# A change to a kernel

A Trainium2 kernel in Tile for eight cores. Each change is traced through the code before it is run; then its result is given, and at the end why.

## The reference

~~~python
import numpy as np
import jax
import jax.numpy as jnp
def _softmax(x, axis=-1):
    return jax.nn.softmax(x, axis=axis)
def _gelu(x):
    return jax.nn.gelu(x, approximate=True)
def _silu(x):
    return jax.nn.silu(x)
def _sigmoid(x):
    return jax.nn.sigmoid(x)
def _layernorm(x, axis=-1, eps=1e-05):
    m = jnp.mean(x, axis=axis, keepdims=True)
    v = jnp.var(x, axis=axis, keepdims=True)
    return (x - m) / jnp.sqrt(v + eps)
def _scatter_add(tgt, idx, src, axis=0):
    return tgt.at[idx].add(src)
def _segment_sum(src, seg, n):
    return jax.ops.segment_sum(src, seg, n)
kernel_name = 'mk_xattn_seq_d1_seqx_r4_17b4b7'
def setup_float32(seed: int=0):
    np.random.seed(seed)
    _w = jnp.asarray
    def _rec_inputs():
        import jax
        import jax.numpy as jnp
        _rk = jax.random.key(0)
        x = -0.000719 + 1.001 * jax.random.normal(jax.random.fold_in(_rk, 1), (8, 512, 320), jnp.float32)
        _lenS = 512 - jax.random.randint(jax.random.fold_in(_rk, 7), (8,), 0, max(1, 512 // 4) + 1, jnp.int32)
        _lenS2 = 512 - jax.random.randint(jax.random.fold_in(_rk, 8), (8,), 0, max(1, 512 // 4) + 1, jnp.int32)
        _ctx_2048P = jax.random.normal(jax.random.fold_in(_rk, 11), (8, 16, 512), jnp.float32)
        _ctx_2048c = jax.random.dirichlet(jax.random.fold_in(_rk, 511), 0.3 * jnp.ones((16,), jnp.float32), (8, 512))
        _ctx_2048t = jnp.einsum('bsk,bkd->bsd', _ctx_2048c, _ctx_2048P)
        _ctx_2048t = _ctx_2048t * jax.lax.rsqrt(jnp.mean(jnp.square(_ctx_2048t)) + 1e-12) * 0.953939
        ctx_2048 = 0.00257118 + 0.99863 * (_ctx_2048t + 0.3 * jax.random.normal(jax.random.fold_in(_rk, 611), (8, 512, 512), jnp.float32))
        fside_S_0 = jax.random.uniform(jax.random.fold_in(_rk, 12), (512,), jnp.float32, 0.0, 0.999706)
        return (x, ctx_2048, fside_S_0)
    x, ctx_2048, fside_S_0 = _rec_inputs()
    def _L0_xattn_setup():
        import jax, jax.numpy as jnp
        import numpy as np
        HEADS = 20
        NUM_TOKENS = 4
        IP_SCALE = 1.0
        SEM_SCALE = 0.5
        RESCALE = 1.0
        EPS = 1e-12
        def _l2norm(x, axis=-1):
            n = jnp.sqrt(jnp.sum(x * x, axis=axis, keepdims=True))
            return x / jnp.maximum(n, EPS)
        key = jax.random.key(0)
        ks = jax.random.split(key, 10)
        B, S, C = (2, 256, 320)
        T, E = (81, 512)
        inp = {'hidden_states': jax.random.normal(ks[0], (B, S, C), jnp.float32), 'encoder_hidden_states': jax.random.normal(ks[1], (B, T, E), jnp.float32), 'spatial_mask': jax.random.uniform(ks[2], (S,), jnp.float32), 'W_q': jax.random.normal(ks[3], (C, C), jnp.float32) * C ** (-0.5), 'W_k': jax.random.normal(ks[4], (E, C), jnp.float32) * E ** (-0.5), 'W_v': jax.random.normal(ks[5], (E, C), jnp.float32) * E ** (-0.5), 'W_k_ip': jax.random.normal(ks[6], (E, C), jnp.float32) * E ** (-0.5), 'W_v_ip': jax.random.normal(ks[7], (E, C), jnp.float32) * E ** (-0.5), 'W_out': jax.random.normal(ks[8], (C, C), jnp.float32) * C ** (-0.5), 'b_out': jnp.zeros((C,), jnp.float32)}
        return inp
    _L0_xattn_all = _L0_xattn_setup()
    _L0_xattn_in = {k: v for k, v in _L0_xattn_all.items() if k in ('W_q', 'W_k', 'W_v', 'W_k_ip', 'W_v_ip', 'W_out', 'b_out')}
    del _L0_xattn_all
    return {'x': x, 'ctx_2048': ctx_2048, 'fside_S_0': fside_S_0, 'L0_xattn_W_q': _L0_xattn_in['W_q'], 'L0_xattn_W_k': _L0_xattn_in['W_k'], 'L0_xattn_W_v': _L0_xattn_in['W_v'], 'L0_xattn_W_k_ip': _L0_xattn_in['W_k_ip'], 'L0_xattn_W_v_ip': _L0_xattn_in['W_v_ip'], 'L0_xattn_W_out': _L0_xattn_in['W_out'], 'L0_xattn_b_out': _L0_xattn_in['b_out']}
def reference_float32(x, ctx_2048, fside_S_0, L0_xattn_W_q, L0_xattn_W_k, L0_xattn_W_v, L0_xattn_W_k_ip, L0_xattn_W_v_ip, L0_xattn_W_out, L0_xattn_b_out):
    import jax
    import jax.numpy as jnp
    def _L0_xattn_ref(hidden_states, encoder_hidden_states, spatial_mask, W_q, W_k, W_v, W_k_ip, W_v_ip, W_out, b_out):
        import jax, jax.numpy as jnp
        import numpy as np
        HEADS = 20
        NUM_TOKENS = 4
        IP_SCALE = 1.0
        SEM_SCALE = 0.5
        RESCALE = 1.0
        EPS = 1e-12
        def _l2norm(x, axis=-1):
            n = jnp.sqrt(jnp.sum(x * x, axis=axis, keepdims=True))
            return x / jnp.maximum(n, EPS)
        B, S, C = hidden_states.shape
        H = HEADS
        Dh = C // H
        attn_scale = Dh ** (-0.5)
        residual = hidden_states
        text_ehs = encoder_hidden_states[:, :-NUM_TOKENS]
        ip_ehs = encoder_hidden_states[:, -NUM_TOKENS:]
        def heads(x):
            return x.reshape(B, -1, H, Dh).transpose(0, 2, 1, 3)
        q = heads(hidden_states @ W_q)
        k_t = heads(text_ehs @ W_k)
        v_t = heads(text_ehs @ W_v)
        scores_t = jnp.einsum('bhsd,bhtd->bhst', q, k_t) * attn_scale
        probs_t = jax.nn.softmax(scores_t, axis=-1)
        text_out = jnp.einsum('bhst,bhtd->bhsd', probs_t, v_t)
        text_out = text_out.transpose(0, 2, 1, 3).reshape(B, S, C)
        k_ip = heads(ip_ehs @ W_k_ip)
        v_ip = heads(ip_ehs @ W_v_ip)
        attn_scores = jnp.einsum('bhsd,bhnd->bhsn', q, k_ip) * attn_scale
        qsem = jnp.einsum('bhst,bte->bhse', probs_t, text_ehs)
        qsem = _l2norm(qsem)
        ip_n = _l2norm(ip_ehs)
        sem = jnp.einsum('bhse,bne->bhsn', qsem, ip_n)
        sem = jax.lax.stop_gradient(sem)
        fused = attn_scores + SEM_SCALE * sem
        probs_ip = jax.nn.softmax(fused, axis=-1)
        probs_ip = probs_ip * spatial_mask[None, None, :, None]
        ip_out = jnp.einsum('bhsn,bhnd->bhsd', probs_ip, v_ip)
        ip_out = ip_out.transpose(0, 2, 1, 3).reshape(B, S, C)
        out = text_out + IP_SCALE * ip_out
        out = out @ W_out + b_out
        out = out + residual
        return out / RESCALE
    x = _L0_xattn_ref(x, ctx_2048, fside_S_0, L0_xattn_W_q, L0_xattn_W_k, L0_xattn_W_v, L0_xattn_W_k_ip, L0_xattn_W_v_ip, L0_xattn_W_out, L0_xattn_b_out)
    return x
_drawn_inputs = setup_float32
def setup_float32(seed=0):
    import zlib
    import numpy as np
    out = dict(_drawn_inputs(seed))
    spreads = {'L0_xattn_b_out': (0.0, 0.1)}
    factors = {}
    for name, (base, spread) in spreads.items():
        noise = np.random.default_rng([zlib.crc32(name.encode()), seed]).standard_normal(out[name].shape)
        drawn = base * np.exp(spread * noise) if base else spread * noise
        out[name] = jnp.asarray(drawn.astype(out[name].dtype))
    for name, factor in factors.items():
        out[name] = (out[name] * factor).astype(out[name].dtype)
    return out
def setup_inputs():
    return {k: jnp.asarray(v).astype(jnp.bfloat16) for k, v in setup_float32(0).items()}
def reference(**inputs):
    out = reference_float32(**{k: v.astype(jnp.float32) for k, v in inputs.items()})
    return jax.tree.map(lambda v: v.astype(jnp.bfloat16), out)
~~~

## The kernel

This version passes the check below.

~~~python
import numpy as np
import ml_dtypes
import concourse.bass as bass
from concourse import mybir
from concourse.masks import make_identity
from contextlib import ExitStack
from concourse.libnrt import PhysicalAddress, get_dma_mask_from_physical, logical_to_physical_core_id
F32 = mybir.dt.float32
BF = mybir.dt.bfloat16
I32 = mybir.dt.int32
ACT = mybir.ActivationFunctionType
ALU = mybir.AluOpType
AX = mybir.AxisListType
ENG = mybir.EngineType
HEADS = [0, 2, 4, 6, 1, 3, 5, 7, 8, 10, 12, 14, 9, 11, 13, 15, 16, 18, 17, 19]
BLK = [0, 0, 1, 1, 2]
SLOT = [h if h < 8 else (h + 4 if h < 16 else h - 8) for h in range(20)]
QORD = [0, 1, 4, 2, 3]
WCH = [0, 2, 1]
TK = [128, 128, 128, 124]
NU = 20
GUARD_STEP = 5
GROUPS = {1: (0,), 2: (1,), 3: (2,), 5: (3, 4), 7: (5, 6), 10: (7, 8, 9), 12: (10, 11), 15: (12, 13, 14), 18: (15, 16, 17)}
BOUND2 = 120.0 ** 2
FULLSUM = (7, 8, 10, 12, 13, 15, 16)
RCAP = 1e12 / 2.0 ** 10
def input_shard_spec():
    return {
        "x": (("core_a", "core_b", "hbm"), None, None),
        "ctx_2048": (("core_a", "core_b", "hbm"), None, None),
    }
def _const():
    ind = np.zeros((128, 32), np.float32)
    mq = np.zeros((128, 5, 20), np.float32)
    mv = np.zeros((128, 3, 32), np.float32)
    par = np.zeros((128, 5), np.float32)
    one = np.zeros((128, 5), np.float32)
    for p in range(128):
        ind[p, p // 32] = 1.0
        for blk in range(3):
            c = blk * 128 + (p if blk < 2 else p % 64)
            if blk < 2 or p < 64:
                sl = SLOT[c // 16]
                mv[p, blk, 16 + sl if sl < 12 else sl - 12] = 1
        g, odd = p // 32, (p // 16) % 2
        for quad in range(5):
            want = quad % 2 if quad < 4 else (0 if g < 2 else 1)
            par[p, quad] = 1.0 if odd == want else 0.0
            if odd == want:
                mq[p, quad, SLOT[HEADS[quad * 4 + g]]] = 1
            one[p, quad] = 1.0 if (odd != want and p % 16 == 0) else 0.0
    f = np.concatenate([mq.reshape(128, 100), mv.reshape(128, 96), par, one], 1)
    return ind.astype(ml_dtypes.bfloat16), f.astype(np.float32)
def kernel(tc, ins, outs):
    nc = tc.nc
    with ExitStack() as st:
        _body(tc, nc, ins, outs[0], st)
def _body(tc, nc, ins, out, st):
    x, ctx, fs = ins["x"], ins["ctx_2048"], ins["fside_S_0"]
    Wq, Wk, Wv = ins["L0_xattn_W_q"], ins["L0_xattn_W_k"], ins["L0_xattn_W_v"]
    Wki, Wvi = ins["L0_xattn_W_k_ip"], ins["L0_xattn_W_v_ip"]
    Wo, bo = ins["L0_xattn_W_out"], ins["L0_xattn_b_out"]
    b_np, f_np = _const()
    b_d = nc.inline_tensor(b_np, name="c_ident")
    f_d = nc.inline_tensor(f_np, name="c_masks")
    PS = bass.MemoryType.PSUM
    pe, dve, act, pool = nc.tensor, nc.vector, nc.scalar, nc.gpsimd
    cst = st.enter_context(tc.tile_pool(name="cst", bufs=1))
    wk = st.enter_context(tc.tile_pool(name="wk", bufs=3))
    fw = st.enter_context(tc.tile_pool(name="fw", bufs=2))
    def ct(shape, dt, name):
        return cst.tile(shape, dt, name=name)
    ctx_sb = ct([128, 4, 512], BF, "ctx_sb")
    x_sb = ct([128, 4, 384], BF, "x_sb")
    wq_sb = ct([128, 3, 384], BF, "wq_sb")
    wk_sb = ct([128, 4, 384], BF, "wk_sb")
    wvg_sb = ct([128, 4, 324], BF, "wvg_sb")
    wki_sb = ct([128, 4, 384], BF, "wki_sb")
    wvi_sb = ct([128, 4, 384], BF, "wvi_sb")
    wf_sb = ct([128, 4, 320], BF, "wf_sb")
    fs_sb = ct([128, 4], BF, "fs_sb")
    ind = ct([128, 32], BF, "ind")
    ident = ct([128, 128], BF, "ident")[:]
    fm = ct([128, 206], F32, "fm")
    ctxT = ct([128, 4, 512], BF, "ctxT")
    xT = ct([128, 3, 512], BF, "xT")
    qM = ct([128, 4, 5, 128], BF, "qM")
    kM = ct([128, 5, 512], BF, "kM")
    sq = ct([128, 2, 5, 512], BF, "sq")
    R = ct([128, 20, 128], BF, "R")
    W = ct([128, 5, 128], BF, "W")
    M = ct([128, 4, 512], BF, "M")
    VG = ct([128, 4, 20, 32], BF, "VG")
    E21 = ct([128, 32], BF, "E21")
    ones = ct([128, 128], BF, "ones")
    warm = ct([128, 512], BF, "warm")
    kbd = ct([128, 5, 20, 4], BF, "kbd")
    vbd = ct([128, 3, 32, 4], BF, "vbd")
    ipkv = ct([128, 2, 3, 4], F32, "ipkv")
    ipsq = ct([128, 4, 4], BF, "ipsq")
    ipr = ct([128, 4], F32, "ipr")
    fs32 = ct([128, 4], F32, "fs32")
    gm = ct([128, 8], F32, "gm")
    gm4 = ct([128, 1], BF, "gm4")
    okb = ct([128, 2], BF, "okb")
    cnt = ct([1, 4], F32, "cnt")
    flag = ct([1, 1], I32, "flag")
    zp = ct([128, 4, 512], BF, "zprev")
    Fs = [ct([128, 512], BF, "F%d" % i) for i in range(2)]
    def r4(w):
        return w.rearrange("(k p) c -> p k c", p=128)
    sy, sc_ = nc.sync, nc.scalar
    act.preload_act_table_set("natural_log_exp_and_others")
    for tb in range(4):
        sy.dma_start(ctx_sb[:, tb, :], ctx[0, tb * 128:(tb + 1) * 128, :])
    make_identity(nc, ident)
    pool.dma_start(fm[:], f_d[:, :])
    pool.dma_start(ind[:], b_d[:, :])
    sy.dma_start(x_sb[:, :, 0:320], r4(x[0]))
    sy.dma_start(wk_sb[:, :, 0:320], r4(Wk[:, :]))
    sy.dma_start(wq_sb[:, 0:2, 0:320], r4(Wq[0:256, :]))
    sy.dma_start(wq_sb[0:64, 2, 0:320], Wq[256:320, :])
    sy.dma_start(wvg_sb[:, :, 0:320], r4(Wv[:, :]))
    dve.memset(warm[:], 0.0)
    pool.memset(x_sb[:, :, 320:384], 0.0)
    pool.memset(wq_sb[64:128, 2, 0:320], 0.0)
    pool.memset(ones[:], 1.0)
    pool.memset(E21[:], 0.0)
    pool.memset(E21[:, 21:22], 1.0)
    pool.memset(VG[:, :, :, 21:32], 0.0)
    pool.memset(VG[:, :, :, 16:17], 1.0)
    pool.memset(wf_sb[:, 1, :], 0.0)
    pool.memset(wf_sb[:, 3, :], 0.0)
    pool.memset(W[:], 0.0)
    Wr = W[:].rearrange("p q (g r) -> p q g r", g=4)
    for quad in range(5):
        for want, gs in (((quad % 2, slice(0, 4)),) if quad < 4 else ((0, slice(0, 2)), (1, slice(2, 4)))):
            r = 16 * (1 - want)
            pool.memset(Wr[:, quad, gs, r:r + 1], -1.0)
    pool.memset(zp[:], 0.0)
    pool.memset(gm[:], 0.0)
    pool.memset(gm4[:], 0.0)
    evb = [ct([128, 8, 320], BF, "ev%d" % i) for i in range(2)]
    for F in Fs:
        pool.memset(F[:, 240:256], 0.0)
        pool.memset(F[:, 240:241], 1.0)
        pool.memset(F[:, 416:512], 0.0)
    sy.dma_start(wki_sb[:, :, 0:320], r4(Wki[:, :]))
    sy.dma_start(wvi_sb[:, :, 0:320], r4(Wvi[:, :]))
    sy.dma_start(wf_sb[:, 0, :], Wo[0:128, :])
    sy.dma_start(wf_sb[:, 2, :], Wo[128:256, :])
    sy.dma_start(wf_sb[0:64, 1, :], Wo[256:320, :])
    sy.dma_start(wf_sb[112:113, 1, :], bo[:].rearrange("(o c) -> o c", o=1))
    sy.dma_start(fs_sb[:], fs[:].rearrange("(k p) -> p k", p=128))
    for w in (wk_sb, wq_sb, wki_sb, wvi_sb):
        pool.tensor_copy(w[:, :, 320:384], w[:, :, 256:320])
    yp = st.enter_context(tc.tile_pool(name="yp", bufs=3, space=PS))
    op = st.enter_context(tc.tile_pool(name="op", bufs=1, space=PS))
    evs = [0]
    def evac(o, i):
        evs[0] += 1
        (dve.tensor_copy if evs[0] % 2 else act.copy)(o, i)
    def k_mm(blk, t):
        for kc in range(4):
            pe.matmul(t[:], wk_sb[:, kc, blk * 128:(blk + 1) * 128], ctxT[:, kc, :], start=kc == 0, stop=kc == 3)
    def q_mm(blk, t):
        for kc in range(3):
            pe.matmul(t[:], wq_sb[:, kc, blk * 128:(blk + 1) * 128], xT[:, kc, :], start=kc == 0, stop=kc == 2)
    def k_of(blk, t, engs, mm=True):
        if mm:
            k_mm(blk, t)
        for q, e in zip([q for q in range(5) if BLK[q] == blk], engs):
            p, o = fm[:, 196 + q:197 + q], fm[:, 201 + q:202 + q]
            if e is dve:
                dve.tensor_scalar(kM[:, q, :], t[:], p, o, ALU.mult, ALU.add)
            else:
                act.activation(kM[:, q, :], t[:], ACT.Identity, bias=o, scale=p)
            pool.tensor_tensor(sq[:, 0, q, :], kM[:, q, :], kM[:, q, :], ALU.mult)
    def q_of(blk, t, engs):
        q_mm(blk, t)
        tv = t[:].rearrange("p (b s) -> p b s", b=4)
        for q, e in zip([q for q in range(5) if BLK[q] == blk], engs):
            p = fm[:, 196 + q:197 + q]
            if e is dve:
                dve.tensor_scalar(qM[:, :, q, :], tv, p, None, ALU.mult)
            else:
                act.mul(qM[:, :, q, :], tv, p)
            sv = sq[:, 1, q, :].rearrange("p (b s) -> p b s", b=4)
            pool.tensor_tensor(sv, qM[:, :, q, :], qM[:, :, q, :], ALU.mult)
    def ytile(shape, dt=F32):
        return yp.tile(shape, dt, name="y", tag="y")
    def gram(j):
        n = 128 * (j + 1)
        t = ytile([128, 512])
        for ec in range(4):
            pe.matmul(t[:, :n], ctxT[:, ec, j * 128:(j + 1) * 128], ctxT[:, ec, 0:n], start=ec == 0, stop=ec == 3)
        def diag():
            (act.copy if j == 1 else dve.tensor_copy)(M[:, j, n - 128:n], t[:, n - 128:n])
        def off():
            if j:
                act.mul(M[:, j, 0:n - 128], t[:, 0:n - 128], 2.0)
        return diag, off
    def ipnorm_a():
        dve.tensor_tensor(ipsq[:], ctxT[:, :, 508:512], ctxT[:, :, 508:512], ALU.mult)
        dve.tensor_copy(wvg_sb[:, :, 320:324], ctxT[:, :, 508:512])
    def ipnorm_b():
        t = ytile([128, 4])
        for ec in range(4):
            pe.matmul(t[:], ones[:], ipsq[:, ec, :], start=ec == 0, stop=ec == 3)
        dve.tensor_scalar(ipr[:], t[:], 1e-24, float(2.0 ** 20), ALU.max, ALU.mult)
    def ipnorm_c():
        act.activation(ipr[:], ipr[:], ACT.Ln)
        act.activation(ipr[:], ipr[:], ACT.Exp, scale=-0.5)
    def ipnorm_d():
        dve.tensor_scalar(ipr[:], ipr[:], float(2.0 ** 21), None, ALU.mult)
    def vg(tb):
        t = ytile([128, 324]) if tb else op.tile([128, 324], F32, name="O", tag="O")
        for ec in range(4):
            pe.matmul(t[:], ctxT[:, ec, tb * 128:(tb + 1) * 128], wvg_sb[:, ec, :], start=ec == 0, stop=ec == 3)
        act.copy(VG[:, tb, 0:16, 0:16].rearrange("p (b a g) d -> p b a g d", b=2, a=2),
                 t[:, 0:256].rearrange("p (b g a d) -> p b a g d", b=2, g=4, a=2))
        act.copy(VG[:, tb, 16:20, 0:16].rearrange("p (a g) d -> p a g d", a=2),
                 t[:, 256:320].rearrange("p (g a d) -> p a g d", g=2, a=2))
        dve.tensor_tensor(VG[:, tb, :, 17:21], t[:, 320:324].unsqueeze(1).broadcast_to([128, 20, 4]),
                          ipr[:].unsqueeze(1).broadcast_to([128, 20, 4]), ALU.mult)
    def ipw_a():
        dve.tensor_copy(fs32[:], fs_sb[:])
        t = ytile([128, 2, 3, 4])
        for z, w in enumerate((wki_sb, wvi_sb)):
            for blk in range(3):
                for ec in range(4):
                    pe.matmul(t[:, z, blk, :], w[:, ec, blk * 128:blk * 128 + 128], ctxT[:, ec, 508:512],
                              start=ec == 0, stop=ec == 3)
        act.copy(ipkv[:], t[:])
        for z, blk in enumerate(BLK):
            pool.tensor_tensor(kbd[:, z, :, :], fm[:, z * 20:z * 20 + 20].unsqueeze(2).broadcast_to([128, 20, 4]),
                               ipkv[:, 0, blk, :].unsqueeze(1).broadcast_to([128, 20, 4]), ALU.mult)
        for blk in range(3):
            off = 100 + blk * 32
            pool.tensor_tensor(vbd[:, blk, :, :], fm[:, off:off + 32].unsqueeze(2).broadcast_to([128, 32, 4]),
                               ipkv[:, 1, blk, :].unsqueeze(1).broadcast_to([128, 32, 4]), ALU.mult)
    def ipw_b():
        t = ytile([128, 320])
        for kc in range(3):
            pe.matmul(t[:], vbd[:, kc, :, :].rearrange("p u n -> p (u n)"), wf_sb[:, WCH[kc], :], start=kc == 0, stop=kc == 2)
        act.copy(wf_sb[0:32, 3, :], t[0:32, :])
        act.copy(wf_sb[64:112, 1, :], t[64:112, :])
    P, Z = {}, {}
    def stiles():
        return [sp.tile([128, 2, 512], F32, name="S%d" % i, tag="S%d" % i) for i in range(2)]
    def scores_at(kq_, qq_, pt):
        S = stiles()
        for tb in range(4):
            for g in range(4):
                pe.matmul(S[g // 2][:, g % 2, tb * 128:(tb + 1) * 128], kq_(32 * g, tb), qq_(32 * g),
                          start=True, stop=True, tile_position=(32 * g, 0))
        for hf in range(2):
            act.activation(pt[:, 2 * hf:2 * hf + 2, :, :].rearrange("p g t s -> p g (t s)"), S[hf][:], ACT.Exp, scale=0.25)
    def sq_of(u):
        return u // 5, QORD[u % 5]
    def scores(u):
        sb, quad = sq_of(u)
        if u not in P:
            P[u] = wk.tile([128, 4, 4, 128], BF, name="P", tag="P", bufs=6)
        scores_at(lambda r, tb: kM[r:r + 32, quad, tb * 128:(tb + 1) * 128], lambda r: qM[r:r + 32, sb, quad, :], P[u])
    def Y_at(p, z, i, cs=((0, 4),), via_act=False, dst=None):
        m = TK[i]
        for c, e in cs:
            w = e - c
            y = dst if dst is not None else ytile([128, w, 128])
            for j in range(i, 4):
                k = TK[j]
                pe.matmul(y[:m, :, :], M[:k, j, i * 128:i * 128 + m], p[:k, c:e, j, :], start=j == i, stop=j == 3)
            zv = z[:m, i, :].rearrange("p (g s) -> p g s", g=4)[:, c:e, :]
            if via_act:
                ysb = fw.tile([128, w, 128], BF, name="ysb", tag="ysb")
                act.copy(ysb[:m, :, :], y[:m, :, :])
                pool.tensor_tensor(zv, ysb[:m, :, :], p[:m, c:e, i, :], ALU.mult)
            else:
                dve.tensor_tensor(zv, y[:m, :, :], p[:m, c:e, i, :], ALU.mult)
    def zadd(z, a, b, e):
        m = TK[b]
        e.tensor_tensor(z[:m, a, :], z[:m, a, :], z[:m, b, :], ALU.add)
    def Y(u, i, *args, **kw):
        if u not in Z:
            Z[u] = wk.tile([128, 4, 512], BF, name="Z", tag="Z", bufs=5)
        Y_at(P[u], Z[u], i, *args, **kw)
    def outp_mm(o, p, z, v, zs):
        for j in range(4):
            k = TK[j]
            for g in range(4):
                pe.matmul(o[32 * g:32 * g + 32, :], v(k, j, g), p[:k, g, j, :],
                          start=j == 0, stop=False, tile_position=(0, 32 * g))
        for j in zs:
            for g in range(4):
                pe.matmul(o[32 * g:32 * g + 32, :], E21[:TK[j], :], z[:TK[j], j, g * 128:(g + 1) * 128],
                          start=False, stop=j == zs[-1], tile_position=(0, 32 * g))
    def outp_at(p, z, v, r, zs):
        o = op.tile([128, 128], F32, name="O", tag="O")
        outp_mm(o, p, z, v, zs)
        act.copy(r, o[:])
    def rix(sb, quad):
        if sb == 0:
            return QORD.index(quad)
        return sb * 5 + (quad if sb < 3 else QORD.index(quad))
    def outp(us):
        n = len(us)
        o = op.tile([128, n, 128], F32, name="O", tag="O")
        lo = min(rix(*sq_of(u)) for u in us)
        for u in us:
            sb, quad = sq_of(u)
            outp_mm(o[:, rix(sb, quad) - lo, :], P[u], Z[u], lambda k, j, g: VG[:k, j, quad * 4 + g, :], (0, 2, 3) if u in (1, 2) else (0,) if u in FULLSUM else (0, 2))
        act.copy(R[:, lo:lo + n, :], o[:])
    fin = {}
    U4 = "p (u n) -> p u n"
    def bc(a, n):
        return a.unsqueeze(2).broadcast_to([128, a.shape[1], n])
    def fin0(sb):
        d = fin[sb] = {}
        n = d["n"] = 20 if sb < 3 else 12
        t = ytile([128, 20, 32], BF) if sb < 3 else op.tile([128, 20, 32], BF, name="O", tag="O")
        for quad in QORD if sb < 3 else QORD[0:3]:
            b, a = divmod(quad, 2)
            if quad < 4:
                dst = t[:, b * 12:b * 12 + 8, :].rearrange("p (g a) r -> p a g r", a=2)[:, a]
            else:
                dst = t[:, 8:12, :].rearrange("p (g a) r -> p a g r", a=2)
            pe.transpose(dst, R[:, rix(sb, quad), :], ident)
        T = d["T"] = fw.tile([128, 20, 32], BF, name="Tt", tag="Tt")
        act.copy(T[:, 0:n, :], t[:, 0:n, :])
        d["sc"] = fw.tile([128, 8, 20], F32, name="sc", tag="sc")
        d["big"] = fw.tile([128, 4, 20, 4], F32, name="big", tag="big")
    def fin0b(sb, i=None):
        d = fin[sb]
        i = ytile([128, 80])[:] if i is None else i
        for quad in range(5):
            pe.matmul(i, qM[:, sb, quad, :], kbd[:, quad, :, :].rearrange("p u n -> p (u n)"),
                      start=quad == 0, stop=quad == 4)
        ips = d["ips"] = fw.tile([128, 80], F32, name="ips", tag="ips")
        act.copy(ips[:], i)
    def sl(sb):
        d = fin[sb]
        n = d["n"]
        return d, n, [d["sc"][:, i, 0:n] for i in range(8)], [d["big"][:, i, 0:n, :] for i in range(4)]
    def fin1(sb):
        d, n, (rden, n2, r, w, mx, sm, rs, rd2), _ = sl(sb)
        T, F = d["T"], Fs[sb % 2]
        dve.reciprocal(rden, T[:, 0:n, 16])
        dve.scalar_tensor_tensor(rd2, rden, float(2.0 ** 20), rden, ALU.mult, ALU.mult)
        dve.scalar_tensor_tensor(n2, T[:, 0:n, 21], 1e-30, rd2, ALU.max, ALU.mult)
        pool.tensor_tensor(F[:, 0:192].rearrange(U4, u=12), T[:, 0:12, 0:16], bc(rden[:, 0:12], 16), ALU.mult)
        if n > 12:
            pool.tensor_tensor(F[:, 256:384].rearrange(U4, u=8), T[:, 12:20, 0:16], bc(rden[:, 12:20], 16), ALU.mult)
    def fin1b(sb):
        d, n, (rden, n2, r, w, mx, sm, rs, rd2), _ = sl(sb)
        act.activation(r, n2, ACT.Ln)
        act.activation(r, r, ACT.Exp, scale=-0.5)
    def fin2(sb):
        fin2x(sb, dve)
        fin2y(sb)
    def fin2x(sb, e):
        d, n, (rden, n2, r, w, mx, sm, rs, rd2), (sem, f1, ee, _) = sl(sb)
        if e is dve:
            dve.scalar_tensor_tensor(w, r, RCAP, rden, ALU.min, ALU.mult)
        else:
            e.tensor_scalar(w, r, RCAP, None, ALU.min)
            e.tensor_tensor(w, w, rden, ALU.mult)
        e.tensor_tensor(sem, d["T"][:, 0:n, 17:21], bc(w, 4), ALU.mult)
        e.tensor_scalar(sem, sem, 2.0, -2.0, ALU.min, ALU.max)
        e.tensor_tensor(f1, sem, d["ips"][:, 0:4 * n].rearrange(U4, u=n), ALU.add)
    def fin2y(sb):
        d, n, (rden, n2, r, w, mx, sm, rs, rd2), (sem, f1, ee, _) = sl(sb)
        dve.tensor_reduce(mx, f1, AX.X, ALU.max)
        dve.tensor_tensor(f1, f1, bc(mx, 4), ALU.subtract)
    def fin2b(sb):
        d, n, (rden, n2, r, w, mx, sm, rs, rd2), (sem, f1, ee, _) = sl(sb)
        act.activation(ee, f1, ACT.Exp, scale=0.25)
    def fin3(sb):
        fin3x(sb)
        fin3y(sb)
    def fin3x(sb):
        fin3s(sb)
        fin3r(sb)
    def fin3s(sb):
        d, n, (rden, n2, r, w, mx, sm, rs, rd2), (sem, f1, ee, pr) = sl(sb)
        dve.tensor_reduce(sm, ee, AX.X, ALU.add)
    def fin3r(sb):
        d, n, (rden, n2, r, w, mx, sm, rs, rd2), _ = sl(sb)
        dve.reciprocal(rs, sm)
    def fin3y(sb, e=None):
        d, n, (rden, n2, r, w, mx, sm, rs, rd2), (sem, f1, ee, pr) = sl(sb)
        F = Fs[sb % 2]
        parts = [(F[:, 192:240], 0, 12), (F[:, 384:416], 12, 20)][:1 if n == 12 else 2]
        if e is pool:
            pool.tensor_scalar(rs, rs, fs32[:, sb:sb + 1], None, ALU.mult)
        for f, a, b in parts:
            f = f.rearrange(U4, u=b - a)
            if e is pool:
                pool.tensor_tensor(f, ee[:, a:b, :], bc(rs[:, a:b], 4), ALU.mult)
            else:
                dve.scalar_tensor_tensor(f, ee[:, a:b, :], fs32[:, sb:sb + 1], bc(rs[:, a:b], 4), ALU.mult, ALU.mult)
    def fin4(sb, chunks=(0, 1, 2, 3)):
        F = Fs[sb % 2]
        t = ytile([128, 4, 128], BF)
        for i, c in enumerate(chunks):
            pe.transpose(t[:, i, :], F[:, c * 128:(c + 1) * 128], ident)
        FT = fw.tile([128, 4, 128], BF, name="FT", tag="FT")
        act.copy(FT[:, 0:len(chunks), :], t[:, 0:len(chunks), :])
        return FT
    def outmm(o, FT, chunks, start, stop):
        for i, c in enumerate(chunks):
            pe.matmul(o, FT[:, i, :], wf_sb[:, c, :], start=start and i == 0, stop=stop and i == len(chunks) - 1)
    def addx(o, sb):
        for kc in range(3):
            w = 128 if kc < 2 else 64
            pe.matmul(o[:, kc * 128:kc * 128 + w], xT[:, kc, sb * 128:(sb + 1) * 128], ident[:, 0:w], start=False, stop=False)
    def fin5(sb):
        o = ytile([128, 320])[:]
        mine = fw.tile([128, 320], BF, name="mine", tag="mine")
        outmm(o, fin[sb]["FT"], range(4), True, True)
        dve.tensor_tensor(mine[:], o, x_sb[:, sb, 0:320], ALU.add)
        send(sb, mine)
    def fin5a(sb):
        o = fin[sb]["o"] = ytile([128, 320])[:]
        outmm(o, fin[sb]["FT"], (0, 1, 2), True, False)
        addx(o, sb)
        pe.matmul(o, fin[sb]["FT"][:, 3, :], wf_sb[:, 3, :], start=False, stop=True)
    def fin5b(cc, sb, o):
        mine = fw.tile([128, 320], BF, name="mine", tag="mine")
        act.copy(mine[:], o)
        send_to_root(cc, sb, mine)
    def send(sb, mine):
        ev = evb[sb]
        with tc.collective(replica_groups=[list(range(8))], shared_outs=[ev[:]], sems=1) as cc:
            (recv,) = cc.sems
            inc = cc.remote_dma_broadcast_einops(ev[:], mine[:], remote_sem=recv, repeat="R p f -> S p R f")
            cc.wait_inc(recv, inc, acquire=[ev[:]])
        nc.sync.dma_start(out[:, sb * 128:(sb + 1) * 128, :].rearrange("r p c -> p r c"), ev[:])
    def send_to_root(cc, sb, mine):
        ev = evb[sb - 2]
        for arm in tc.SwitchCoreId([ENG.Pool]):
            gather(cc, cc.sems[sb - 2], arm, ev, mine)
        rows = out[:, sb * 128:(sb + 1) * 128, :].rearrange("r p c -> p r c")
        nc.sync.dma_start(rows[:, 0, :], mine[:])
        nc.sync.dma_start(rows[:, 1:8, :], ev[:, 1:8, :])
    def gather(cc, recv, arm, ev, mine):
        rank, node = arm.logical % 8, arm.node_id_4
        first = arm.logical - rank
        phys = [logical_to_physical_core_id(first + r, node) for r in range(8)]
        to = PhysicalAddress.from_phys(phys[0], node_id=node)
        masks = [get_dma_mask_from_physical(c, phys[0]) for c in phys]
        if rank:
            cc.remote_dma(ev[:, rank, :], mine[:], remote_sem=recv, pid=to.pnc, routing_id=to.rid, dma_engine_mask=masks[rank])
        else:
            cc.wait_entry_barrier(synchronizes=[ev[:]])
            cc.wait_inc(recv, sum(m.bit_count() for m in masks[1:]), acquire=[ev[:]])
    def keep_warm(n):
        t = ytile([128, 512])
        for _ in range(n):
            pe.matmul(t[:], warm[:, 0:128], warm[:], start=True, stop=True)
    def last():
        a, b = NU - 2, NU - 1
        F = Fs[1]
        def tv(u):
            return t4.rearrange("p (g a) r -> p a g r", a=2)[:, 0 if u == a else 1]
        def pv(u):
            for g in range(4):
                for j in range(4):
                    k = TK[j]
                    pe.matmul(tv(u)[:, g, 0:21], P[u][:k, g, j, :], VG[:k, j, sq_of(u)[1] * 4 + g, 0:21],
                              start=u == a and g == 0 and j == 0, stop=u == b and g == 3 and j == 3)
        def zr(u, j):
            k = TK[j]
            for g in range(4):
                h = 2 * g + (0 if u == a else 1)
                pe.matmul(tz[:, h:h + 1], Z[u][:k, j, g * 128:(g + 1) * 128], ones[:k, 0:1],
                          start=u == a and j == 0 and g == 0, stop=u == b and j == 0 and g == 3)
        scores(b)
        fin2(2)
        Y(a, 0)
        outp(GROUPS[a])
        fin2b(2)
        b0, b1 = stiles()
        t4 = b0[:, 0, 0:256].rearrange("p (h r) -> p h r", h=8)
        o = b1[:, 0, 0:320]
        Y(a, 1)
        fin3x(2)
        fin0(3)
        tz = op.tile([128, 8], F32, name="O", tag="O")
        Y(a, 2)
        fin3y(2, pool)
        Y(a, 3, via_act=True)
        fin0b(3, b0[:, 1, 0:80])
        fin1(3)
        fin1b(3)
        Y(b, 3, dst=b1[:, 1, :].rearrange("p (g s) -> p g s", g=4))
        Y(b, 2)
        fin2x(3, pool)
        with tc.collective(replica_groups=[list(range(8))], shared_outs=[e[:] for e in evb], sems=2,
                           alternate_barrier_sems=True) as cc:
            rest(a, b, F, b1, t4, o, tz, pv, zr, cc)
    def rest(a, b, F, b1, t4, o, tz, pv, zr, cc):
        pv(a)
        Y(b, 1)
        for j in range(4):
            zr(a, j)
        Y(b, 0, ((0, 2),), dst=b1[:, 1, 0:256].rearrange("p (g s) -> p g s", g=2))
        pv(b)
        l = fw.tile([128, 8, 8], F32, name="l", tag="l")
        lb = fw.tile([128, 4, 8, 4], F32, name="lb", tag="lb")
        rden, rd2, n2, r, mx, sm, rs = [l[:, i, :] for i in range(7)]
        g2, sem, f1, ee = [lb[:, i] for i in range(4)]
        dve.reciprocal(rden, t4[:, :, 16])
        Y(b, 0, ((2, 4),))
        dve.scalar_tensor_tensor(rd2, rden, float(2.0 ** 20), rden, ALU.mult, ALU.mult)
        dve.tensor_tensor(g2, t4[:, :, 17:21], bc(rden, 4), ALU.mult)
        fin[2]["FT"] = fin4(2)
        zr(b, 3)
        zr(b, 2)
        zr(b, 1)
        zr(b, 0)
        dve.scalar_tensor_tensor(n2, tz[:], 1e-30, rd2, ALU.max, ALU.mult)
        act.activation(r, n2, ACT.Ln)
        act.activation(r, r, ACT.Exp, scale=-0.5)
        fin2y(3)
        fin2b(3)
        fin5a(2)
        dve.tensor_tensor(F[:, 256:384].rearrange(U4, u=8), t4[:, :, 0:16], bc(rden, 16), ALU.mult)
        dve.scalar_tensor_tensor(sem, bc(r, 4), RCAP, g2, ALU.min, ALU.mult)
        fin3s(3)
        dve.tensor_scalar(sem, sem, 2.0, -2.0, ALU.min, ALU.max)
        fin3r(3)
        dve.tensor_tensor(f1, sem, fin[3]["ips"][:, 48:80].rearrange(U4, u=8), ALU.add)
        dve.tensor_reduce(mx, f1, AX.X, ALU.max)
        dve.tensor_tensor(f1, f1, bc(mx, 4), ALU.subtract)
        fin3y(3)
        FT = fin4(3, (2, 0))
        fin5b(cc, 2, fin[2]["o"])
        keep_warm(1)
        outmm(o, FT, (2, 0), True, False)
        act.activation(ee, f1, ACT.Exp, scale=0.25)
        addx(o, 3)
        FT = fin4(3, (1,))
        keep_warm(1)
        outmm(o, FT, (1,), False, False)
        dve.tensor_reduce(sm, ee, AX.X, ALU.add)
        dve.reciprocal(rs, sm)
        dve.scalar_tensor_tensor(F[:, 384:416].rearrange(U4, u=8), ee, fs32[:, 3:4], bc(rs, 4), ALU.mult, ALU.mult)
        FT = fin4(3, (3,))
        outmm(o, FT, (3,), False, True)
        fin5b(cc, 3, o)
    def guard_norms(z):
        t = ytile([128, 512])
        for g in range(4):
            pe.matmul(t[32 * g:32 * g + 32, :], ind[:], sq[:, z, g, :], start=True, stop=True, tile_position=(0, 32 * g))
        dve.tensor_reduce(gm[:, z:z + 1], t[:], AX.X, ALU.max)
    def guard_norms4():
        t = ytile([128, 512])
        for z in range(2):
            pe.matmul(t[32 * z:32 * z + 32, :], ind[:], sq[:, z, 4, :], start=True, stop=True, tile_position=(0, 32 * z))
        dve.tensor_reduce(gm4[0:64, 0:1], t[0:64, :], AX.X, ALU.max)
    def guard_ok():
        t = op.tile([128, 2], F32, name="O", tag="O")
        for z in range(2):
            pe.matmul(t[0:32, z:z + 1], ident[:, 32 * z:32 * z + 32], gm4[:], start=True, stop=True, tile_position=(0, 0))
        dve.tensor_copy(gm[0:32, 2:4], t[0:32, :])
        for z in range(2):
            dve.tensor_tensor(gm[:, 4 + z:5 + z], gm[:, 2 * z:2 * z + 1], gm[:, 2 * z + 1:2 * z + 2], ALU.mult)
        dve.tensor_scalar(okb[:], gm[:, 4:6], BOUND2, None, ALU.is_le)
    def guard_flag():
        t = op.tile([32, 2], F32, name="O", tag="O")
        pe.matmul(t[:], ones[:, 0:32], okb[:], start=True, stop=True, tile_position=(0, 0))
        dve.tensor_reduce(cnt[:, 0:1], t[0:1, :], AX.X, ALU.add)
        dve.tensor_scalar(flag[:], cnt[:, 0:1], 255.5, None, ALU.is_lt)
    def fallback():
        mx = ct([128, 4], F32, "mx")
        pt = ct([128, 4, 4, 128], BF, "ptmp")
        zt = ct([128, 4, 512], BF, "ztmp")
        k1 = ct([128, 512], BF, "k1")
        q1 = ct([128, 128], BF, "q1")
        w1 = ct([128, 128], BF, "w1")
        v1 = ct([128, 4, 4, 32], BF, "v1")
        r1 = ct([128, 128], BF, "r1")
        g = GUARD_STEP
        fl = "p o s -> p (o s)"
        with tc.For_i(0, 5, 1) as qd:
            dve.tensor_copy(k1[:], kM[:, bass.ds(qd, 1), :].rearrange(fl))
            with tc.For_i(0, 4, 1) as sb:
                cur = qM[:, bass.ds(sb, 1), bass.ds(qd, 1), :].rearrange("p b o s -> p (b o s)")
                dve.tensor_copy(q1[:], cur)
                S = stiles()
                for r in range(4):
                    pe.matmul(S[r // 2][:, r % 2, 0:508], q1[32 * r:32 * r + 32, :], k1[32 * r:32 * r + 32, 0:508],
                              start=True, stop=True, tile_position=(32 * r, 0))
                for r in range(2):
                    dve.tensor_reduce(mx[:, 2 * r:2 * r + 2], S[r][:, :, 0:508], AX.X, ALU.max)
                dve.tensor_tensor(w1[:].rearrange("p (g r) -> p g r", g=4),
                                  W[:, bass.ds(qd, 1), :].rearrange("p o (g r) -> p (o g) r", g=4),
                                  mx[:].unsqueeze(2).broadcast_to([128, 4, 32]), ALU.mult)
                t = ytile([128, 128], BF)
                pe.transpose(t[:], w1[:], ident)
                dve.tensor_tensor(cur, q1[:], t[:], ALU.add)
        with tc.For_i(0, g + 2, 1) as u:
            qd = u % 5
            dve.tensor_copy(k1[:], kM[:, bass.ds(qd, 1), :].rearrange(fl))
            dve.tensor_copy(q1[:], qM[:].rearrange("p b q s -> p (b q) s")[:, bass.ds(u, 1), :].rearrange(fl))
            dve.tensor_copy(v1[:], VG[:, :, bass.ds(qd * 4, 4), :])
            scores_at(lambda r, tb: k1[r:r + 32, tb * 128:(tb + 1) * 128], lambda r: q1[r:r + 32, :], pt)
            for i in range(4):
                Y_at(pt, zt, i)
            zadd(zt, 0, 1, dve)
            zadd(zt, 2, 3, dve)
            outp_at(pt, zt, lambda k, j, g: v1[:k, j, g, :], r1[:], (0, 2))
            dve.tensor_copy(R[:, bass.ds(u, 1), :].rearrange(fl), r1[:])
            dve.tensor_copy(P[g][:], P[g + 1][:])
            dve.tensor_copy(P[g + 1][:], pt[:])
            for i in range(4):
                m = TK[i]
                dve.tensor_copy(Z[g][:m, i, :], zp[:m, i, :])
                dve.tensor_copy(zp[:m, i, :], zt[:m, i, :])
    steps = {u: [[], [], [], [], []] for u in range(NU - 2)}
    steps[1][0] = [lambda: k_of(1, ytile([128, 512]), (dve, act))]
    steps[1][1] = [lambda: q_of(1, ytile([128, 512]), (act, dve))]
    steps[4][1] = [guard_ok]
    steps[2][1] = [ipw_a]
    steps[6][2] = [ipw_b]
    steps[5][4] = [guard_flag]
    for sb in range(3):
        b = 5 * sb + 6
        for ph, sl_, f in ((0, 1, fin0), (1, 1, fin0b), (1, 4, fin1), (1, 0, fin1b),
                           (2, 4, fin2), (2, 0, fin2b),
                           (5, 4, fin3),
                           (5, 3, lambda sb: fin[sb].__setitem__("FT", fin4(sb))), (6, 1, fin5)):
            if b + ph < NU - 2:
                steps[b + ph][sl_].append(lambda sb=sb, f=f: f(sb))
    fv = []
    def man():
        return tc.manual_schedule(engines={ENG.PE, ENG.Activation, ENG.DVE})
    def step(u):
        scores(u + 1)
        for f in steps[u][4]:
            f()
        for i in range(4):
            Y(u, i)
            if i == 1:
                zadd(Z[u], 0, 1, pool)
            if i == 3 and u not in (1, 2):
                zadd(Z[u], 2, 3, pool)
                if u in FULLSUM:
                    zadd(Z[u], 0, 2, pool)
            for f in steps[u][i]:
                f()
        if u in (2, 3):
            guard_norms(u - 2)
        if u == GUARD_STEP:
            fv.append(nc.values_load(flag[0:1, 0:1], engines=[ENG.PE, ENG.Activation, ENG.DVE, ENG.Pool, ENG.SP]))
        if u in GROUPS:
            outp(GROUPS[u])
        if u == 3:
            guard_norms4()
    with man():
        with tc.tile_pool(name="pp", bufs=4, space=PS) as pp:
            def ptile(shape, dt):
                return pp.tile(shape, dt, name="pt", tag="pt")
            t = ptile([128, 512], F32)
            for _ in range(4):
                pe.matmul(t[:], warm[:, 0:128], warm[:], start=True, stop=True)
            for tb in range(4):
                t = ptile([128, 4, 128], BF)
                for ec in range(4):
                    pe.transpose(t[:, ec, :], ctx_sb[:, tb, ec * 128:(ec + 1) * 128], ident)
                evac(ctxT[:, :, tb * 128:(tb + 1) * 128], t[:])
            d0, _ = gram(0)
            d0()
            ipnorm_a()
            d1, o1 = gram(1)
            d1()
            o1()
            d2, o2 = gram(2)
            xt = []
            for sb in range(4):
                t = ptile([128, 3, 128], BF)
                for kc in range(3):
                    pe.transpose(t[:, kc, :], x_sb[:, sb, kc * 128:(kc + 1) * 128], ident)
                evac(xT[:, :, sb * 128:(sb + 1) * 128], t[:])
            d2()
            o2()
            ipnorm_b()
            k_of(0, ytile([128, 512]), (dve, dve))
            q_of(0, op.tile([128, 512], F32, name="O", tag="O"), (act, act))
            d3, o3 = gram(3)
        sp = st.enter_context(tc.tile_pool(name="sp", bufs=1, space=PS, reuse_waits="tile"))
        scores(0)
        d3()
        ipnorm_c()
        o3()
        k_of(2, ytile([128, 512]), (dve,))
        q_of(2, ytile([128, 512]), (dve,))
        ipnorm_d()
        vg(0)
        vg(1)
        scores(1)
        Y(0, 0)
        vg(2)
        Y(0, 1)
        zadd(Z[0], 0, 1, pool)
        vg(3)
        Y(0, 2)
        Y(0, 3)
        zadd(Z[0], 2, 3, pool)
        for u in range(1, GUARD_STEP):
            step(u)
        step(GUARD_STEP)
    with tc.If(fv[0] != 0, preferred_fallthrough_block=True):
        fallback()
    with man():
        for u in range(GUARD_STEP + 1, NU - 2):
            step(u)
        last()
~~~

## The check

Each version is built for the chip and then run in the instruction-level simulator with its race detector on. The run must end, and the outputs must be finite and agree with the reference within bounds. A version can fail by a data race, a semaphore race, a deadlock, NaN or inf, wrong values, a read of memory that it has not written, or a refusal by the build. The simulator fills memory that was never written with NaN and refuses most reads of bytes that still belong to an earlier tile. Tile gives a tile its slot at its first write; tiles of one tag take their slots in the order in which the code first writes them, while other ready work may be reordered; a deadlock over slots is found when the kernel is built.

## Change 1, to the kernel above

~~~diff
--- before.py
+++ after.py
@@ -571,7 +571,7 @@
         t = op.tile([32, 2], F32, name="O", tag="O")
         pe.matmul(t[:], ones[:, 0:32], okb[:], start=True, stop=True, tile_position=(0, 0))
         dve.tensor_reduce(cnt[:, 0:1], t[0:1, :], AX.X, ALU.add)
-        dve.tensor_scalar(flag[:], cnt[:, 0:1], 255.5, None, ALU.is_lt)
+        dve.tensor_scalar(flag[:], cnt[:, 0:1], 255.5, None, ALU.is_ge)
     def fallback():
         mx = ct([128, 4], F32, "mx")
         pt = ct([128, 4, 4, 128], BF, "ptmp")
~~~

### Trace

1. The diff has one hunk, in `guard_flag`: `dve.tensor_scalar(flag[:], cnt[:, 0:1], 255.5, None, ALU.is_lt)` gets `ALU.is_ge`. It touches `flag` ([1,1] int32) and reads `cnt` ([1,4] fp32, column 0). No tag, bank, semaphore or shape changes. The only reader of `flag` is `nc.values_load(flag[0:1, 0:1], ...)` in step 5, which feeds `tc.If(fv[0] != 0, ...)`.

2. Value of `cnt`. `okb` is [128,2], with 1 where the product of norm maxima is at most `BOUND2` = 14400. `pe.matmul(t[:], ones[:, 0:32], okb[:], ...)` sums 128 partitions per column, and the reduce adds two columns, so all-ok gives 256. Before: 256 < 255.5 is 0 and `fallback()` is skipped. After: 256 >= 255.5 is 1 and it runs.

3. Are all entries ok with these inputs? A head has 16 dimensions with q and k entries near unit variance, so a squared norm is about 16 and its maximum some tens (plus 1 for the constant row of `kM`). A product of a few thousand is below 14400. Thus every core now enters `fallback()`, which the earlier version left unexecuted.

4. Does the build change? Both branches were already emitted, with the same allocations and operands, and `is_ge` is another comparison in the same Vector instruction. Nothing in the build hangs on it.

5. First loop of `fallback`: for each `qd` and `sb`, `mx` takes the row maximum over columns 0:508, and `w1` is `W` (-1 at r = 16*(1-want)) times `mx`. Its transpose is added to `cur`. `kM` holds 1 in that row (`one[p, quad]` where odd != want and p % 16 == 0), so the maximum is subtracted from the scores. `kbd` is masked to odd == want, so later `fin0b` is unaffected. Softmax stays invariant; this closes.

6. Does the second loop read unwritten bytes? `pt` is fully written by two Exp activations; `zt` is written on `:m` rows (124 for i = 3) and read on `:m`; `zp` was memset; `VG` columns 0:16, 16, 17:21 and 21:32 are all written. `P[5]` and `P[6]` exist, since step 5 called `scores(6)`, and `Z[5]` exists. No NaN source appears: the shifted scores have maximum near 0 and a denominator near or above 1.

7. Unit handover at the end. Trips u = 0..6. After u = 6, `P[g]` holds unit 5 and `P[g + 1]` unit 6; `Z[g]` takes the old `zp`, which is unit 5. For those, `sq_of(5)` = (1, 0) and `sq_of(6)` = (1, 1), while the loop uses flat `qM` index u, hence sb 1, quads 0 and 1. They agree.

8. Which quad does each `R` slot get for sb 0? The loop has `qd = u % 5`, takes `qM` viewed as `(b q)` at u, and writes `R[:, bass.ds(u, 1), :]`. So slots 0,1,2,3,4 get quads 0,1,2,3,4.

9. Which does the main path expect? `rix(0, quad)` returns `QORD.index(quad)` with `QORD = [0, 1, 4, 2, 3]`: quad 0 in slot 0, 1 in 1, 4 in 2, 2 in 3, 3 in 4. `outp` had filled `R` that way through groups (0,), (1,), (2,), (3, 4), all before the If. The fallback overwrites slots 2, 3, 4 in another order.

10. Is slot 2 rewritten before use? `fin0(0)` sits in `steps[6]`, after the If, and reads `R[:, rix(sb, quad), :]`. Later `outp` calls write only units 5 and up: (5, 6) at step 7, slots 5 and 6. So quad 4 is read from quad 2's output, quad 2 from quad 3's, and quad 3 from quad 4's.

11. Effect: 12 of 20 heads in query block sb 0 carry another head's numerator, denominator and semantic sums. `fin1` divides each by its own denominator, so all is finite, but `wf_sb` projects it with the wrong rows of `W_out`. The 128 rows per core of block 0 differ by a sizeable part of the attention term. Blocks 1 to 3 keep their order.

12. Weighing: the branch is taken on every core, and the slot permutation is certain on every schedule. No earlier NaN, unwritten read or wait cycle appears in the printed lines of the fallback. The forecast is finite outputs wrong in the first 128 rows of each batch entry.

Verdict before the run: it gives wrong values (chance of passing: 5 in 100).

### Result

The version gave wrong values.

~~~text
AssertionError: relative error 2.327968e-01 > 2e-2
assert 0.23279682942519672 < 0.02
~~~

## Trying a fix

Steps 8 to 10 found this fault: relative error 2.327968e-01 against 2e-2 fits `fallback` writing quad `u` to `R` slot `u`, while `rix(0, quad)` expects `QORD.index(quad)`. One slot order is needed; `rix` is the single place that `outp` and `fin0` share, and its general line already gives it.

~~~diff
--- before.py
+++ after.py
@@ -301,6 +301,4 @@
         act.copy(r, o[:])
     def rix(sb, quad):
-        if sb == 0:
-            return QORD.index(quad)
         return sb * 5 + (quad if sb < 3 else QORD.index(quad))
     def outp(us):
~~~

Block 0 now uses slot = quad in `outp`, `fallback` and `fin0`. Units 3 and 4 are quads 2 and 3, so the group copy covers slots 2 and 3; unit 2 goes to slot 4, and none overlap. Slots 5 and 6 are unchanged. Tile counts and banks stay as they were. The remaining risk is a smaller numerical fault of the fallback that the permutation hid; the max shift, `Z[5]`, `P[5]` and `P[6]` trace as consistent, so passing is likely. Chance of passing: 92 in 100.

The patched version passed the check.

The run confirms that one slot order for `R` brings the outputs within bounds with the fallback taken. It was not run on a chip. The patch cures the fault and adds no ordering or wait. It keeps the whole change, so a core with a norm product above `BOUND2` would now skip `fallback()`; no run tested such inputs. The store `R[:, bass.ds(u, 1), :]` in `fallback` could be mended instead, so that for `u` below 5 the output goes to the slot given by `QORD.index(u)` (not by `QORD[u]`), and slots 5 and 6 stay as they are; no run tried this.

## Why change 1 failed

The rule comes from the code: every writer of `R` has to use the slot order by which `fin0` reads it after the If. In the kernel before change 1 the fallback had the same mismatch, but `is_lt` gave 0 for a count of 256 and the branch was skipped. There only `outp` wrote `R`, through the same `rix` that read it. A chip would compute the same wrong values (not run).

The trace in hindsight. Steps 8 to 10 decided the case and hold. The counts of 256 and of 12 heads hold on recount.

Step 3 rested on an estimate of the norms. The failing result supports it: had any core's guard failed before the change, that core would have taken the fallback and spoiled its block 0, yet that kernel passed. The patched version still has `is_ge` and passed, which supports steps 5 to 7: the shift, the written bytes and the handover of units 5 and 6 gave accepted values in the simulator. The trace named no second fault, and the run showed none.

To carry over. When a change makes a rarely taken branch run, compare the slot order in which that branch writes a shared buffer with the index function by which the code after the join reads it, one slot at a time.
